# A change to a kernel

A Trainium2 kernel in Tile for eight cores. Each change is traced through the code before it is run; then its result is given, and at the end why.

## The inputs

From the reference program:

~~~python
kernel_name = 'mk_flamingo_gated_d1_seqx_r4_1efb4c'
~~~

The reference program's inputs, by name, type and shape, before any split over the cores:

~~~text
x: bfloat16 [8, 256, 512]
ctx_512: bfloat16 [8, 256, 128]
g_xattn: bfloat16 [1]
g_ffn: bfloat16 [1]
L0_xattn_q_norm_w: bfloat16 [512]
L0_xattn_k_norm_w: bfloat16 [128]
L0_xattn_w_out: bfloat16 [512, 512]
L0_ffn_A: bfloat16 [64, 16, 512]
L0_ffn_B: bfloat16 [64, 512, 16]
L0_ffn_W: bfloat16 [512, 512]
L0_ffn_bias: bfloat16 [512]
~~~

## The kernel

This version passes the check below.

~~~python
import math
import numpy as np
import ml_dtypes
import concourse.bass as bass
import concourse.tile as tile
from concourse import mybir
from concourse.libnrt import PhysicalAddress, get_dma_mask_from_physical, logical_to_physical_core_id
BF = mybir.dt.bfloat16
F32 = mybir.dt.float32
ALU = mybir.AluOpType
ACTF = mybir.ActivationFunctionType
AX = mybir.AxisListType
T = 256
C = 512
NT = 2
HD = 32
NEG = -1e30
def input_shard_spec():
    ax = ("core_a", "core_b", "hbm")
    return {"x": (ax, None, None), "ctx_512": (ax, None, None)}
def _consts():
    inv = 1.0 / 10000.0 ** (np.arange(0, HD, 2, dtype=np.float32) / HD)
    fr = np.outer(np.arange(T, dtype=np.float32), inv)
    emb = np.concatenate([fr, fr], -1)
    cos, sin = np.cos(emb), np.sin(emb)
    sgn = np.concatenate([-np.ones(16), np.ones(16)])
    sin = sin * sgn[None]
    cos = cos.reshape(NT, 128, HD).transpose(1, 0, 2).reshape(128, NT * HD)
    sin = sin.reshape(NT, 128, HD).transpose(1, 0, 2).reshape(128, NT * HD)
    p = np.arange(128)
    ident = np.eye(128)
    mq = np.where(p[None, :] > p[:, None], NEG, 0.0)
    mk = mq.T.copy()
    bd = (p[:, None] // 64 == p[None, :] // 64) / 16.0
    ff = (p[:, None] % 64 == np.arange(64)[None, :]) * 1.0
    ones = np.ones((128, 32))
    parts = dict(cos=cos, sin=sin, ident=ident, mq=mq, mk=mk, bd=bd, ff=ff, ones=ones)
    off, o = {}, 0
    for k, v in parts.items():
        off[k] = (o, v.shape[1])
        o += v.shape[1]
    arr = np.concatenate(list(parts.values()), 1).astype(ml_dtypes.bfloat16)
    return arr, off
def kernel(tc, ins, outs):
    nc = tc.nc
    x, ctx = ins["x"], ins["ctx_512"]
    wo_d, A_d, B_d, W_d = (ins[k][:] for k in ("L0_xattn_w_out", "L0_ffn_A", "L0_ffn_B", "L0_ffn_W"))
    out = outs[0][:]
    carr, coff = _consts()
    cdram = nc.inline_tensor(carr)
    X = mybir.AxisListType.X
    import contextlib
    with contextlib.ExitStack() as st:
        sb = st.enter_context(tc.sbuf_pool(name="sb", bufs=1))
        wk = st.enter_context(tc.sbuf_pool(name="wk", bufs=2))
        pt_pool = st.enter_context(tc.sbuf_pool(name="ptp", bufs=6))
        big = st.enter_context(tc.psum_pool(name="big", bufs=3))
        one = st.enter_context(tc.psum_pool(name="one", bufs=2))
        x_sb = sb.tile([128, NT, C], BF, name="x_sb")
        cst = sb.tile([128, carr.shape[1]], BF, name="cst")
        ctx_sb = sb.tile([128, NT, 128], BF, name="ctx_sb")
        qw = sb.tile([128, C], BF, name="qw")
        kw = sb.tile([128, 128], BF, name="kw")
        g2 = sb.tile([128, 2], BF, name="g2")
        bias_b = sb.tile([128, C], BF, name="bias_b")
        w_sb = sb.tile([128, 4, C], BF, name="w_sb")
        wo_sb = sb.tile([128, 4, C], BF, name="wo_sb")
        A_sb = sb.tile([128, 8, C], BF, name="A_sb")
        B_sb = sb.tile([128, 8200], BF, name="B_sb")
        nc.sync.dma_start(out=x_sb[:], in_=x[0].rearrange("(t p) c -> p t c", p=128))
        nc.sync.dma_start(out=ctx_sb[:], in_=ctx[0].rearrange("(t p) c -> p t c", p=128))
        nc.sync.dma_start(out=cst[:], in_=cdram[:, :])
        nc.scalar.dma_start(out=qw[:], in_=ins["L0_xattn_q_norm_w"][:].partition_broadcast(128))
        nc.scalar.dma_start(out=kw[:], in_=ins["L0_xattn_k_norm_w"][:].partition_broadcast(128))
        wo_nat = sb.tile([128, 4, C], BF, name="wo_nat")
        nc.sync.dma_start(out=wo_nat[:], in_=wo_d.rearrange("(a p) e -> p a e", p=128))
        nc.sync.dma_start(out=g2[:, 0:1], in_=ins["g_xattn"][:].partition_broadcast(128))
        nc.sync.dma_start(out=g2[:, 1:2], in_=ins["g_ffn"][:].partition_broadcast(128))
        Av = A_d.rearrange("a (rh r8) h -> rh a r8 h", rh=2)
        nc.sync.dma_start(out=A_sb[0:64], in_=Av[0])
        nc.sync.dma_start(out=A_sb[64:128], in_=Av[1])
        nc.sync.dma_start(out=w_sb[:], in_=W_d.rearrange("(a p) e -> p a e", p=128))
        nc.sync.dma_start(out=bias_b[:], in_=ins["L0_ffn_bias"][:].partition_broadcast(128))
        Bv = B_d.rearrange("a j r -> a (j r)")
        nc.gpsimd.dma_start(out=B_sb[0:64, 8:8200], in_=Bv)
        nc.gpsimd.dma_start(out=B_sb[64:128, 0:8192], in_=Bv)
        def cc(name):
            o, n = coff[name]
            return cst[:, o : o + n]
        ident, bd, ff, ones = cc("ident"), cc("bd"), cc("ff"), cc("ones")
        cosv = cc("cos").rearrange("p (t d) -> p t d", t=NT)
        sinv = cc("sin").rearrange("p (t d) -> p t d", t=NT)
        bcst = sb.tile([128, 2], F32, name="bcst")
        nc.vector.memset(bcst[:, 0:1], 1e-10)
        nc.vector.memset(bcst[:, 1:2], 1e-5)
        ssq = sb.tile([128, NT], F32, name="ssq")
        junk = sb.tile([128, 128], BF, name="junk")
        for t in range(NT):
            nc.scalar.activation(junk[:], ctx_sb[:, t, :], ACTF.Square, accum_out=ssq[:, t : t + 1])
        rk = sb.tile([128, NT], F32, name="rk")
        nc.scalar.activation(rk[:], ssq[:], ACTF.Ln, scale=1.0 / 128, bias=bcst[:, 1:2])
        nc.scalar.activation(rk[:], rk[:], ACTF.Exp, scale=-0.5)
        tg = sb.tile([128, 2], F32, name="tg")
        nc.scalar.activation(tg[:], g2[:], ACTF.Exp, scale=2.0)
        nc.vector.tensor_scalar(tg[:], tg[:], 1.0, None, ALU.add)
        nc.vector.reciprocal(tg[:], tg[:])
        nc.vector.tensor_scalar(tg[:], tg[:], -2.0, 1.0, ALU.mult, ALU.add)
        def bc(ap, shape):
            return ap.to_broadcast(shape) if hasattr(ap, "to_broadcast") else ap.broadcast_to(shape)
        def tables(w, nh, name):
            cw = sb.tile([128, NT, nh * HD], BF, name="c" + name)
            sw = sb.tile([128, NT, nh * HD], BF, name="s" + name)
            w3 = w.rearrange("p (h d) -> p h d", d=HD)
            w4 = w.rearrange("p (h s d) -> p h s d", s=2, d=16)
            for t in range(NT):
                nc.gpsimd.tensor_tensor(
                    cw[:, t, :].rearrange("p (h d) -> p h d", d=HD),
                    w3,
                    cosv[:, t, :].unsqueeze(1).broadcast_to([128, nh, HD]),
                    ALU.mult,
                )
                so = sw[:, t, :].rearrange("p (h s d) -> p h s d", s=2, d=16)
                for s in range(2):
                    nc.gpsimd.tensor_tensor(
                        so[:, :, s, :],
                        w4[:, :, 1 - s, :],
                        sinv[:, t, s * 16 : s * 16 + 16].unsqueeze(1).broadcast_to([128, nh, 16]),
                        ALU.mult,
                    )
            return cw, sw
        ckw, skw = tables(kw[:], 4, "kw")
        cqw, sqw = tables(qw[:], 16, "qw")
        kn = sb.tile([128, NT, 128], BF, name="kn")
        for t in range(NT):
            nc.vector.tensor_scalar(kn[:, t, :], ctx_sb[:, t, :], rk[:, t : t + 1], None, ALU.mult)
        k1 = sb.tile([128, NT, 128], BF, name="k1")
        k2 = sb.tile([128, NT, 128], BF, name="k2")
        kr = sb.tile([128, NT, 128], BF, name="kr")
        nc.vector.tensor_tensor(k1[:], kn[:], ckw[:], ALU.mult)
        for s in range(2):
            v = lambda a: a[:].rearrange("p t (h s d) -> p (t h) s d", s=2, d=16)
            nc.vector.tensor_tensor(v(k2)[:, :, s, :], v(kn)[:, :, 1 - s, :], v(skw)[:, :, s, :], ALU.mult)
        nc.vector.tensor_tensor(kr[:], k1[:], k2[:], ALU.add)
        kT = sb.tile([128, NT * 128], BF, name="kT")
        psk = one.tile([128, 1024], BF, name="tp")
        for t in range(NT):
            nc.tensor.transpose(psk[:, t * 128 : t * 128 + 128], kr[:, t, :], ident)
        nc.scalar.copy(kT[:], psk[:, 0:256])
        qT = sb.tile([128, NT, 4, 128], BF, name="qT")
        for t in range(NT):
            st6 = wk.tile([128, 6], F32, name="st6")
            mv_ = wk.tile([128, 2], F32, name="mv_")
            r = wk.tile([128, 1], F32, name="r")
            nc.vector.bn_stats(st6[:], x_sb[:, t, :])
            nc.vector.bn_aggr(mv_[:], st6[:])
            nc.scalar.activation(r[:], mv_[:, 1:2], ACTF.Ln, scale=1.0 + 1e-5, bias=bcst[:, 0:1])
            nc.scalar.activation(r[:], r[:], ACTF.Exp, scale=-0.5)
            q = wk.tile([128, C], BF, name="q")
            q1 = wk.tile([128, C], BF, name="q1")
            q2 = wk.tile([128, C], BF, name="q2")
            qr = wk.tile([128, C], BF, name="qr")
            nc.vector.tensor_scalar(q[:], x_sb[:, t, :], mv_[:, 0:1], r[:], ALU.subtract, ALU.mult)
            nc.vector.tensor_tensor(q1[:], q[:], cqw[:, t, :], ALU.mult)
            v = lambda a: a.rearrange("p (h s d) -> p h s d", s=2, d=16)
            for s in range(2):
                nc.vector.tensor_tensor(v(q2[:])[:, :, s, :], v(q[:])[:, :, 1 - s, :], v(sqw[:, t, :])[:, :, s, :], ALU.mult)
            vin = lambda a: a[:].rearrange("p (c n d) -> p c n d", c=4, n=4)
            vout = qr[:].rearrange("p (n c d) -> p c n d", c=4, n=4)
            nc.vector.tensor_tensor(vout, vin(q1), vin(q2), ALU.add)
            psq = one.tile([128, 1024], BF, name="tp")
            for n in range(4):
                nc.tensor.transpose(psq[:, n * 128 : n * 128 + 128], qr[:, n * 128 : n * 128 + 128], ident)
            nc.scalar.copy(qT[:, t].rearrange("p n q -> p (n q)"), psq[:, 0:512])
        for a in range(4):
            nc.gpsimd.tensor_copy(
                wo_sb[:, a, :].rearrange("p (n c d) -> p c n d", n=4, c=4),
                wo_nat[:, a, :].rearrange("p (c n d) -> p c n d", c=4, n=4),
            )
        woT = sb.tile([128, 4, C], BF, name="woT")
        for n2 in range(2):
            ps = one.tile([128, 1024], BF, name="tp")
            for k in range(2):
                n = n2 * 2 + k
                for jc in range(4):
                    src = wo_sb[:, jc, n * 128 : n * 128 + 128]
                    nc.tensor.transpose(ps[:, k * 512 + jc * 128 : k * 512 + jc * 128 + 128], src, ident)
            nc.scalar.activation(woT[:, n2 * 2 : n2 * 2 + 2, :].rearrange("p a b -> p (a b)"), ps[:], ACTF.Copy, scale=tg[:, 0:1])
        AT = sb.tile([128, 4, 8, 128], BF, name="AT")
        for hc in range(4):
            ps = one.tile([128, 1024], BF, name="tp")
            for r8 in range(8):
                nc.tensor.transpose(ps[:, r8 * 128 : r8 * 128 + 128], A_sb[:, r8, hc * 128 : hc * 128 + 128], ident)
            nc.vector.tensor_copy(AT[:, hc].rearrange("p a b -> p (a b)"), ps[:])
        WT = sb.tile([128, 4, C], BF, name="WT")
        for h2 in range(2):
            ps = one.tile([128, 1024], BF, name="tp")
            for k in range(2):
                hc = h2 * 2 + k
                for jc in range(4):
                    nc.tensor.transpose(ps[:, k * 512 + jc * 128 : k * 512 + jc * 128 + 128], w_sb[:, jc, hc * 128 : hc * 128 + 128], ident)
            nc.scalar.copy(WT[:, h2 * 2 : h2 * 2 + 2, :].rearrange("p a b -> p (a b)"), ps[:])
        tgb = sb.tile([128, C], F32, name="tgb")
        nc.gpsimd.tensor_scalar(tgb[:], bias_b[:], tg[:, 1:2], None, ALU.mult)
        mq4 = cc("mq").unsqueeze(1)
        mk4 = cc("mk").unsqueeze(1).broadcast_to([128, 4, 128])
        scale = 1.0 / math.sqrt(HD)
        mine = sb.tile([128, NT, C], BF, name="mine")
        nm = sb.tile([128, NT, 16], BF, name="nm")
        for t in range(NT):
            nk = (t + 1) * 128
            hb = 8 if t == 0 else 4
            for i in range(16 // hb):
                psA = big.tile([128, hb, nk], F32, name="big")
                for b in range(2):
                    m = hb // 2
                    nc.tensor.matmul(
                        psA[:, b * m : b * m + m, t * 128 : t * 128 + 128],
                        ident,
                        mq4.broadcast_to([128, m, 128]),
                        start=True,
                        stop=False,
                        skip_group_check=True,
                    )
                for h in range(hb):
                    c, n = divmod(i * hb + h, 4)
                    nc.tensor.matmul(
                        psA[:, h, :],
                        qT[32 * c : 32 * c + 32, t, n, :],
                        kT[32 * c : 32 * c + 32, 0:nk],
                        start=False,
                        stop=True,
                        skip_group_check=True,
                    )
                nc.vector.tensor_reduce(nm[:, t, i * hb : i * hb + hb], psA[:], X, ALU.max, negate=True)
            units = [(c, kt) for c in range(4) for kt in range(t + 1)]
            pts = {}
            for u in range(0, len(units), 2):
                psS = big.tile([128, 2, 4, 128], F32, name="big")
                PT = pt_pool.tile([128, 2, 4, 128], BF, name="PT")
                for k in range(2):
                    c, kt = units[u + k]
                    nc.tensor.matmul(psS[:, k], kT[32 * c : 32 * c + 32, kt * 128 : kt * 128 + 128], qT[32 * c : 32 * c + 32, t, :, :], start=True, stop=False, skip_group_check=True)
                    if kt == t:
                        nc.tensor.matmul(psS[:, k], ident, mk4, start=False, stop=False, skip_group_check=True)
                    for n in range(4):
                        nc.tensor.matmul(psS[:, k, n, :], nm[:, t, c * 4 + n : c * 4 + n + 1].broadcast_to([128, 128]), ident, start=False, stop=True, skip_group_check=True)
                    pts[c, kt] = PT[:, k].rearrange("p n q -> p (n q)")
                nc.scalar.activation(PT[:].rearrange("p a n q -> p (a n q)"), psS[:].rearrange("p a n q -> p (a n q)"), ACTF.Exp, scale=scale)
            psO = big.tile([128, 2, 512], F32, name="big")
            for c in range(4):
                for kt in range(t + 1):
                    for w in range(2):
                        lhs = ctx_sb[:, kt, 32 * c : 32 * c + 32] if w == 0 else ones
                        nc.tensor.matmul(psO[32 * c : 32 * c + 32, w, :], lhs, pts[c, kt], start=kt == 0, stop=kt == t, skip_group_check=True, tile_position=(0, 32 * c))
            rs = wk.tile([128, 512], F32, name="rs")
            nc.scalar.activation(rs[:], psO[:, 1, :], ACTF.Ln)
            nc.scalar.activation(rs[:], rs[:], ACTF.Exp, scale=-1.0)
            OT = wk.tile([128, 4, 128], BF, name="OT")
            nc.vector.tensor_tensor(OT[:].rearrange("p n q -> p (n q)"), psO[:, 0, :], rs[:], ALU.mult)
            psX = one.tile([128, 512], F32, name="tp")
            for n in range(4):
                nc.tensor.matmul(psX[:], OT[:, n, :], woT[:, n, :], start=n == 0, stop=n == 3)
            x2 = wk.tile([128, C], F32, name="x2")
            s2 = wk.tile([128, 1], F32, name="s2")
            nc.vector.scalar_tensor_tensor(x2[:], psX[:], 1.0, x_sb[:, t, :], ALU.mult, ALU.add, accum_out=s2[:])
            xc = wk.tile([128, C], BF, name="xc")
            nc.vector.tensor_scalar(xc[:], x2[:], 512.0, s2[:], ALU.mult, ALU.subtract)
            x2b = wk.tile([128, C], F32, name="x2b")
            nc.gpsimd.tensor_tensor(x2b[:], x2[:], tgb[:], ALU.add)
            r2 = wk.tile([128, 1], F32, name="r2")
            junk2 = wk.tile([128, C], BF, name="junk2")
            nc.scalar.activation(junk2[:], xc[:], ACTF.Square, scale=1.0 / 512, accum_out=r2[:])
            nc.scalar.activation(r2[:], r2[:], ACTF.Ln, scale=1.0 / 512, bias=bcst[:, 1:2])
            nc.scalar.activation(r2[:], r2[:], ACTF.Exp, scale=-0.5)
            nc.vector.tensor_scalar(r2[:], r2[:], tg[:, 1:2], 1.0 / 512, ALU.mult, ALU.mult)
            psx = one.tile([128, 1024], BF, name="tp")
            for hc in range(4):
                nc.tensor.transpose(psx[:, hc * 128 : hc * 128 + 128], xc[:, hc * 128 : hc * 128 + 128], ident)
            xT = wk.tile([128, 4, 128], BF, name="xT")
            nc.vector.tensor_copy(xT[:].rearrange("p a b -> p (a b)"), psx[:, 0:512])
            psV = big.tile([128, 8, 128], F32, name="big")
            for r8 in range(8):
                for hc in range(4):
                    nc.tensor.matmul(psV[:, r8, :], AT[:, hc, r8, :], xT[:, hc, :], start=hc == 0, stop=hc == 3)
            sq = wk.tile([128, 8, 128], BF, name="sq")
            nc.scalar.activation(sq[:].rearrange("p a b -> p (a b)"), psV[:].rearrange("p a b -> p (a b)"), ACTF.Square, scale=1.0 / 512)
            psN = one.tile([128, 64], F32, name="tp")
            for r8 in range(8):
                nc.tensor.matmul(psN[:], sq[:, r8, :], ff, start=r8 == 0, stop=r8 == 7)
            top = wk.tile([128, 8], F32, name="top")
            nc.vector.max(top[:], psN[:])
            mask = wk.tile([128, 2, 64], BF, name="mask")
            nc.vector.tensor_scalar(mask[:], psN[:].unsqueeze(1).broadcast_to([128, 2, 64]), top[:, 3:4], None, ALU.is_ge)
            psM = one.tile([128, 128], F32, name="tp")
            nc.tensor.matmul(psM[:], mask[:].rearrange("p a b -> p (a b)"), ident)
            mE = wk.tile([128, 128], BF, name="mE")
            nc.vector.tensor_copy(mE[:], psM[:])
            mE8 = mE[:].unsqueeze(1).broadcast_to([128, 8, 128])
            mv = wk.tile([128, 8, 128], BF, name="mv")
            nc.vector.tensor_tensor(mv[:], psV[:], mE8, ALU.mult)
            psE = big.tile([128, 8, 128], F32, name="big")
            for k in range(2):
                nc.tensor.matmul(psE[:, k * 4 : k * 4 + 4, :], bd, mv[:, k * 4 : k * 4 + 4, :])
            u = wk.tile([128, 8, 128], BF, name="u")
            nc.vector.tensor_tensor(u[:], psE[:], mE8, ALU.mult)
            psF = one.tile([128, 512], F32, name="tp")
            for hc in range(4):
                nc.tensor.matmul(psF[:], xT[:, hc, :], WT[:, hc, :], start=hc == 0, stop=False)
            Bs = B_sb[:, 8:8200].rearrange("p (j r) -> p j r", r=16)
            for r8 in range(8):
                nc.tensor.matmul(psF[:], u[:, r8, :], Bs[:, :, r8], start=False, stop=r8 == 7)
            nc.vector.scalar_tensor_tensor(mine[:, t, :], psF[:], r2[:], x2b[:], ALU.mult, ALU.add)
        recv = sb.tile([128, 8, NT, C], BF, name="recv")
        outv = out.rearrange("r (t p) c -> p r t c", p=128)
        with tc.collective(replica_groups=[list(range(8))], shared_outs=[recv[:]], sems=1) as col:
            for arm in tc.SwitchCoreId([mybir.EngineType.Pool], n=128):
                rank = arm.logical % 8
                dst_phys = logical_to_physical_core_id(arm.logical - rank, arm.node_id_4, trn_type="TRN2")
                pa = PhysicalAddress.from_phys(dst_phys, node_id=arm.node_id_4)
                mask_ = get_dma_mask_from_physical(arm.pa.phys, dst_phys)
                if rank != 0:
                    eng = [e for e in range(16) if mask_ >> e & 1]
                    col.remote_dma(recv[:, rank], mine[:], remote_sem=col.sems[0], pid=pa.pnc, routing_id=pa.rid, dma_engine_mask=sum(1 << e for e in eng[:8]))
                else:
                    col.wait_entry_barrier(synchronizes=[recv[:]])
                    col.wait_inc(col.sems[0], 7 * 8, acquire=[recv[:]])
                    nc.gpsimd.dma_start(out=outv[:, 1:8], in_=recv[:, 1:8])
                    nc.gpsimd.dma_start(out=outv[:, 0], in_=mine[:])
~~~

## The check

Each version is built for the chip and then run in the instruction-level simulator with its race detector on. The run must end, and the outputs must be finite and agree with the reference within bounds. A version can fail by a data race, a semaphore race, a deadlock, NaN or inf, wrong values, a read of memory that it has not written, or a refusal by the build. The simulator fills memory that was never written with NaN and refuses most reads of bytes that still belong to an earlier tile. Tile gives a tile its slot at its first write; tiles of one tag take their slots in the order in which the code first writes them, while other ready work may be reordered; a deadlock over slots is found when the kernel is built.

## Change 1, to the kernel above

~~~diff
--- before.py
+++ after.py
@@ -1,3 +1,4 @@
+import contextlib
 import math
 import numpy as np
 import ml_dtypes
@@ -9,12 +10,12 @@
 F32 = mybir.dt.float32
 ALU = mybir.AluOpType
 ACTF = mybir.ActivationFunctionType
-AX = mybir.AxisListType
+ENG = mybir.EngineType
 T = 256
 C = 512
 NT = 2
 HD = 32
-NEG = -1e30
+EPS = 1e-5
 def input_shard_spec():
     ax = ("core_a", "core_b", "hbm")
     return {"x": (ax, None, None), "ctx_512": (ax, None, None)}
@@ -29,12 +30,9 @@
     sin = sin.reshape(NT, 128, HD).transpose(1, 0, 2).reshape(128, NT * HD)
     p = np.arange(128)
     ident = np.eye(128)
-    mq = np.where(p[None, :] > p[:, None], NEG, 0.0)
-    mk = mq.T.copy()
     bd = (p[:, None] // 64 == p[None, :] // 64) / 16.0
     ff = (p[:, None] % 64 == np.arange(64)[None, :]) * 1.0
-    ones = np.ones((128, 32))
-    parts = dict(cos=cos, sin=sin, ident=ident, mq=mq, mk=mk, bd=bd, ff=ff, ones=ones)
+    parts = dict(cos=cos, sin=sin, ident=ident, bd=bd, ff=ff)
     off, o = {}, 0
     for k, v in parts.items():
         off[k] = (o, v.shape[1])
@@ -48,14 +46,11 @@
     out = outs[0][:]
     carr, coff = _consts()
     cdram = nc.inline_tensor(carr)
-    X = mybir.AxisListType.X
-    import contextlib
     with contextlib.ExitStack() as st:
         sb = st.enter_context(tc.sbuf_pool(name="sb", bufs=1))
         wk = st.enter_context(tc.sbuf_pool(name="wk", bufs=2))
-        pt_pool = st.enter_context(tc.sbuf_pool(name="ptp", bufs=6))
-        big = st.enter_context(tc.psum_pool(name="big", bufs=3))
-        one = st.enter_context(tc.psum_pool(name="one", bufs=2))
+        big = st.enter_context(tc.psum_pool(name="big", bufs=2))
+        one = st.enter_context(tc.psum_pool(name="one", bufs=4))
         x_sb = sb.tile([128, NT, C], BF, name="x_sb")
         cst = sb.tile([128, carr.shape[1]], BF, name="cst")
         ctx_sb = sb.tile([128, NT, 128], BF, name="ctx_sb")
@@ -67,199 +62,191 @@
         wo_sb = sb.tile([128, 4, C], BF, name="wo_sb")
         A_sb = sb.tile([128, 8, C], BF, name="A_sb")
         B_sb = sb.tile([128, 8200], BF, name="B_sb")
-        nc.sync.dma_start(out=x_sb[:], in_=x[0].rearrange("(t p) c -> p t c", p=128))
+        mine = [sb.tile([128, C], BF, name=f"mine{t}") for t in range(NT)]
+        recv = [sb.tile([128, 8, C], BF, name=f"recv{t}") for t in range(NT)]
+        outv = out.rearrange("r (t p) c -> p r t c", p=128)
+        st.enter_context(tc.manual_schedule())
+        xv = x[0].rearrange("(t p) c -> p t c", p=128)
         nc.sync.dma_start(out=ctx_sb[:], in_=ctx[0].rearrange("(t p) c -> p t c", p=128))
-        nc.sync.dma_start(out=cst[:], in_=cdram[:, :])
-        nc.scalar.dma_start(out=qw[:], in_=ins["L0_xattn_q_norm_w"][:].partition_broadcast(128))
+        nc.scalar.dma_start(out=cst[:], in_=cdram[:, :])
+        nc.sync.dma_start(out=x_sb[:, 0], in_=xv[:, 0])
         nc.scalar.dma_start(out=kw[:], in_=ins["L0_xattn_k_norm_w"][:].partition_broadcast(128))
-        wo_nat = sb.tile([128, 4, C], BF, name="wo_nat")
-        nc.sync.dma_start(out=wo_nat[:], in_=wo_d.rearrange("(a p) e -> p a e", p=128))
-        nc.sync.dma_start(out=g2[:, 0:1], in_=ins["g_xattn"][:].partition_broadcast(128))
-        nc.sync.dma_start(out=g2[:, 1:2], in_=ins["g_ffn"][:].partition_broadcast(128))
+        nc.sync.dma_start(out=qw[:], in_=ins["L0_xattn_q_norm_w"][:].partition_broadcast(128))
+        nc.scalar.dma_start(out=g2[:, 0:1], in_=ins["g_xattn"][:].partition_broadcast(128))
+        nc.sync.dma_start(out=x_sb[:, 1], in_=xv[:, 1])
+        nc.sync.dma_start(out=wo_sb[:], in_=wo_d.rearrange("(a p) e -> p a e", p=128))
         Av = A_d.rearrange("a (rh r8) h -> rh a r8 h", rh=2)
         nc.sync.dma_start(out=A_sb[0:64], in_=Av[0])
         nc.sync.dma_start(out=A_sb[64:128], in_=Av[1])
+        nc.sync.dma_start(out=g2[:, 1:2], in_=ins["g_ffn"][:].partition_broadcast(128))
         nc.sync.dma_start(out=w_sb[:], in_=W_d.rearrange("(a p) e -> p a e", p=128))
         nc.sync.dma_start(out=bias_b[:], in_=ins["L0_ffn_bias"][:].partition_broadcast(128))
         Bv = B_d.rearrange("a j r -> a (j r)")
-        nc.gpsimd.dma_start(out=B_sb[0:64, 8:8200], in_=Bv)
-        nc.gpsimd.dma_start(out=B_sb[64:128, 0:8192], in_=Bv)
+        nc.sync.dma_start(out=B_sb[0:64, 8:8200], in_=Bv)
+        nc.sync.dma_start(out=B_sb[64:128, 0:8192], in_=Bv)
         def cc(name):
             o, n = coff[name]
             return cst[:, o : o + n]
-        ident, bd, ff, ones = cc("ident"), cc("bd"), cc("ff"), cc("ones")
+        ident, bd, ff = cc("ident"), cc("bd"), cc("ff")
         cosv = cc("cos").rearrange("p (t d) -> p t d", t=NT)
         sinv = cc("sin").rearrange("p (t d) -> p t d", t=NT)
-        bcst = sb.tile([128, 2], F32, name="bcst")
-        nc.vector.memset(bcst[:, 0:1], 1e-10)
-        nc.vector.memset(bcst[:, 1:2], 1e-5)
+        nc.scalar.preload_act_table_set("exp_and_others")
+        npw = sb.tile([128, 3], F32, name="npw")
+        nc.gpsimd.memset(npw[:, 0:2], -0.5)
+        nc.gpsimd.memset(npw[:, 2:3], -1.0)
+        def rsqrt(dst, src, a, b):
+            nc.gpsimd.tensor_scalar(dst, src, a, b, ALU.mult, ALU.add)
+            nc.gpsimd.tensor_tensor(dst, dst, npw[:, 0 : dst.shape[1]], ALU.pow)
+        krz = sb.tile([128, NT, 4, 128], BF, name="krz")
+        vau = sb.tile([128, NT, 4, 34], BF, name="vau")
+        nc.gpsimd.memset(krz[:], 0.0)
+        nc.gpsimd.memset(vau[:, :, :, 32:34], 1.0)
+        def flat(ap):
+            n = len(ap.shape)
+            return ap if n == 2 else ap.rearrange("p a b -> p (a b)") if n == 3 else ap.rearrange("p a b c -> p (a b c)")
         ssq = sb.tile([128, NT], F32, name="ssq")
         junk = sb.tile([128, 128], BF, name="junk")
+        rk = sb.tile([128, NT], F32, name="rk")
         for t in range(NT):
             nc.scalar.activation(junk[:], ctx_sb[:, t, :], ACTF.Square, accum_out=ssq[:, t : t + 1])
-        rk = sb.tile([128, NT], F32, name="rk")
-        nc.scalar.activation(rk[:], ssq[:], ACTF.Ln, scale=1.0 / 128, bias=bcst[:, 1:2])
-        nc.scalar.activation(rk[:], rk[:], ACTF.Exp, scale=-0.5)
-        tg = sb.tile([128, 2], F32, name="tg")
-        nc.scalar.activation(tg[:], g2[:], ACTF.Exp, scale=2.0)
-        nc.vector.tensor_scalar(tg[:], tg[:], 1.0, None, ALU.add)
-        nc.vector.reciprocal(tg[:], tg[:])
-        nc.vector.tensor_scalar(tg[:], tg[:], -2.0, 1.0, ALU.mult, ALU.add)
-        def bc(ap, shape):
-            return ap.to_broadcast(shape) if hasattr(ap, "to_broadcast") else ap.broadcast_to(shape)
-        def tables(w, nh, name):
-            cw = sb.tile([128, NT, nh * HD], BF, name="c" + name)
-            sw = sb.tile([128, NT, nh * HD], BF, name="s" + name)
-            w3 = w.rearrange("p (h d) -> p h d", d=HD)
-            w4 = w.rearrange("p (h s d) -> p h s d", s=2, d=16)
-            for t in range(NT):
-                nc.gpsimd.tensor_tensor(
-                    cw[:, t, :].rearrange("p (h d) -> p h d", d=HD),
-                    w3,
-                    cosv[:, t, :].unsqueeze(1).broadcast_to([128, nh, HD]),
-                    ALU.mult,
+        rsqrt(rk[:], ssq[:], 1.0 / 128, EPS)
+        SC = 1.0 / math.sqrt(HD)
+        def rot(dst, src, sn, nh):
+            v = lambda a: a.rearrange("p h (s d) -> p h s d", s=2)
+            for s in range(2):
+                nc.vector.tensor_tensor(
+                    v(dst)[:, :, s, :], v(src)[:, :, 1 - s, :], sn[:, s * 16 : s * 16 + 16].unsqueeze(1).broadcast_to([128, nh, 16]), ALU.mult
                 )
-                so = sw[:, t, :].rearrange("p (h s d) -> p h s d", s=2, d=16)
-                for s in range(2):
-                    nc.gpsimd.tensor_tensor(
-                        so[:, :, s, :],
-                        w4[:, :, 1 - s, :],
-                        sinv[:, t, s * 16 : s * 16 + 16].unsqueeze(1).broadcast_to([128, nh, 16]),
-                        ALU.mult,
-                    )
-            return cw, sw
-        ckw, skw = tables(kw[:], 4, "kw")
-        cqw, sqw = tables(qw[:], 16, "qw")
-        kn = sb.tile([128, NT, 128], BF, name="kn")
-        for t in range(NT):
-            nc.vector.tensor_scalar(kn[:, t, :], ctx_sb[:, t, :], rk[:, t : t + 1], None, ALU.mult)
-        k1 = sb.tile([128, NT, 128], BF, name="k1")
-        k2 = sb.tile([128, NT, 128], BF, name="k2")
-        kr = sb.tile([128, NT, 128], BF, name="kr")
-        nc.vector.tensor_tensor(k1[:], kn[:], ckw[:], ALU.mult)
-        for s in range(2):
-            v = lambda a: a[:].rearrange("p t (h s d) -> p (t h) s d", s=2, d=16)
-            nc.vector.tensor_tensor(v(k2)[:, :, s, :], v(kn)[:, :, 1 - s, :], v(skw)[:, :, s, :], ALU.mult)
-        nc.vector.tensor_tensor(kr[:], k1[:], k2[:], ALU.add)
-        kT = sb.tile([128, NT * 128], BF, name="kT")
-        psk = one.tile([128, 1024], BF, name="tp")
-        for t in range(NT):
-            nc.tensor.transpose(psk[:, t * 128 : t * 128 + 128], kr[:, t, :], ident)
-        nc.scalar.copy(kT[:], psk[:, 0:256])
+        kn = sb.tile([128, NT, 4, 32], BF, name="kn")
+        k1 = sb.tile([128, NT, 4, 32], BF, name="k1")
+        k2 = sb.tile([128, NT, 4, 32], BF, name="k2")
+        kTz = sb.tile([128, NT, 4, 128], BF, name="kTz")
+        def k_path():
+            for t in range(NT):
+                nc.vector.scalar_tensor_tensor(
+                    kn[:, t].rearrange("p a b -> p (a b)"), ctx_sb[:, t, :], rk[:, t : t + 1], kw[:], ALU.mult, ALU.mult
+                )
+            nc.vector.tensor_tensor(k1[:], kn[:], cosv.unsqueeze(2).broadcast_to([128, NT, 4, HD]), ALU.mult)
+            for t in range(NT):
+                rot(k2[:, t], kn[:, t], sinv[:, t], 4)
+            for t in range(NT):
+                kout = krz[:, t].rearrange("p a b -> p (a b)")
+                kout = bass_diag(kout)
+                nc.vector.tensor_tensor(kout, k1[:, t], k2[:, t], ALU.add)
+        def bass_diag(ap):
+            return ap_diag(ap)
+        def ap_diag(ap):
+            v = ap.rearrange("p (x d) -> p x d", d=32)
+            return v[:, 0:16:5, :]
+        def k_T():
+            ps = one.tile([128, 1024], BF, name="tp")
+            for t in range(NT):
+                for c in range(4):
+                    nc.tensor.transpose(ps[:, (t * 4 + c) * 128 : (t * 4 + c) * 128 + 128], krz[:, t, c, :], ident)
+            for t in range(NT):
+                nc.scalar.copy(kTz[:, t].rearrange("p a b -> p (a b)"), ps[:, t * 512 : t * 512 + 512])
         qT = sb.tile([128, NT, 4, 128], BF, name="qT")
-        for t in range(NT):
+        qr_ = {}
+        def q_path(t):
             st6 = wk.tile([128, 6], F32, name="st6")
             mv_ = wk.tile([128, 2], F32, name="mv_")
             r = wk.tile([128, 1], F32, name="r")
             nc.vector.bn_stats(st6[:], x_sb[:, t, :])
             nc.vector.bn_aggr(mv_[:], st6[:])
-            nc.scalar.activation(r[:], mv_[:, 1:2], ACTF.Ln, scale=1.0 + 1e-5, bias=bcst[:, 0:1])
-            nc.scalar.activation(r[:], r[:], ACTF.Exp, scale=-0.5)
-            q = wk.tile([128, C], BF, name="q")
-            q1 = wk.tile([128, C], BF, name="q1")
-            q2 = wk.tile([128, C], BF, name="q2")
+            rsqrt(r[:], mv_[:, 1:2], 1.0 + EPS, EPS * EPS)
+            q = wk.tile([128, 16, HD], BF, name="q")
+            qn = wk.tile([128, 16, HD], BF, name="qn")
+            q1 = wk.tile([128, 16, HD], BF, name="q1")
+            q2 = wk.tile([128, 16, HD], BF, name="q2")
             qr = wk.tile([128, C], BF, name="qr")
-            nc.vector.tensor_scalar(q[:], x_sb[:, t, :], mv_[:, 0:1], r[:], ALU.subtract, ALU.mult)
-            nc.vector.tensor_tensor(q1[:], q[:], cqw[:, t, :], ALU.mult)
-            v = lambda a: a.rearrange("p (h s d) -> p h s d", s=2, d=16)
-            for s in range(2):
-                nc.vector.tensor_tensor(v(q2[:])[:, :, s, :], v(q[:])[:, :, 1 - s, :], v(sqw[:, t, :])[:, :, s, :], ALU.mult)
-            vin = lambda a: a[:].rearrange("p (c n d) -> p c n d", c=4, n=4)
+            f = lambda a: a[:].rearrange("p h d -> p (h d)")
+            nc.vector.tensor_scalar(f(q), x_sb[:, t, :], mv_[:, 0:1], r[:], ALU.subtract, ALU.mult)
+            nc.vector.tensor_tensor(f(qn), f(q), qw[:], ALU.mult)
+            nc.vector.tensor_tensor(q1[:], qn[:], cosv[:, t, :].unsqueeze(1).broadcast_to([128, 16, HD]), ALU.mult)
+            rot(q2[:], qn[:], sinv[:, t], 16)
+            vin = lambda a: a[:].rearrange("p (c n) d -> p c n d", c=4)
             vout = qr[:].rearrange("p (n c d) -> p c n d", c=4, n=4)
             nc.vector.tensor_tensor(vout, vin(q1), vin(q2), ALU.add)
-            psq = one.tile([128, 1024], BF, name="tp")
+            qr_[t] = qr
+        def q_T(t):
+            ps = one.tile([128, 1024], BF, name="tp")
             for n in range(4):
-                nc.tensor.transpose(psq[:, n * 128 : n * 128 + 128], qr[:, n * 128 : n * 128 + 128], ident)
-            nc.scalar.copy(qT[:, t].rearrange("p n q -> p (n q)"), psq[:, 0:512])
-        for a in range(4):
-            nc.gpsimd.tensor_copy(
-                wo_sb[:, a, :].rearrange("p (n c d) -> p c n d", n=4, c=4),
-                wo_nat[:, a, :].rearrange("p (c n d) -> p c n d", c=4, n=4),
-            )
+                nc.tensor.transpose(ps[:, n * 128 : n * 128 + 128], qr_[t][:, n * 128 : n * 128 + 128], ident)
+            nc.scalar.copy(qT[:, t].rearrange("p n q -> p (n q)"), ps[:, 0:512])
+        tg = sb.tile([128, 2], F32, name="tg")
+        def tanh_g(i):
+            s = tg[:, i : i + 1]
+            nc.scalar.activation(s, g2[:, i : i + 1], ACTF.Exp, scale=2.0)
+            nc.gpsimd.tensor_scalar(s, s, 1.0, None, ALU.add)
+            nc.gpsimd.tensor_tensor(s, s, npw[:, 2:3], ALU.pow)
+            nc.gpsimd.tensor_scalar(s, s, -2.0, 1.0, ALU.mult, ALU.add)
         woT = sb.tile([128, 4, C], BF, name="woT")
-        for n2 in range(2):
-            ps = one.tile([128, 1024], BF, name="tp")
-            for k in range(2):
-                n = n2 * 2 + k
+        AT = sb.tile([128, 4, 8, 128], BF, name="AT")
+        WT = sb.tile([128, 4, C], BF, name="WT")
+        tgb = sb.tile([128, C], F32, name="tgb")
+        def tr_sq(src, k2, evac):
+            ps = one.tile([128, 1024], BF, name="tp")
+            for k in range(2):
                 for jc in range(4):
-                    src = wo_sb[:, jc, n * 128 : n * 128 + 128]
-                    nc.tensor.transpose(ps[:, k * 512 + jc * 128 : k * 512 + jc * 128 + 128], src, ident)
-            nc.scalar.activation(woT[:, n2 * 2 : n2 * 2 + 2, :].rearrange("p a b -> p (a b)"), ps[:], ACTF.Copy, scale=tg[:, 0:1])
-        AT = sb.tile([128, 4, 8, 128], BF, name="AT")
-        for hc in range(4):
+                    nc.tensor.transpose(
+                        ps[:, k * 512 + jc * 128 : k * 512 + jc * 128 + 128], src[:, jc, (k2 * 2 + k) * 128 : (k2 * 2 + k) * 128 + 128], ident
+                    )
+            evac(ps)
+        def wo_T(k2):
+            def evac(ps):
+                nc.scalar.activation(woT[:, k2 * 2 : k2 * 2 + 2, :].rearrange("p a b -> p (a b)"), ps[:], ACTF.Copy, scale=tg[:, 0:1])
+            tr_sq(wo_sb, k2, evac)
+        def W_T(k2):
+            tr_sq(w_sb, k2, lambda ps: nc.vector.tensor_copy(WT[:, k2 * 2 : k2 * 2 + 2, :].rearrange("p a b -> p (a b)"), ps[:]))
+        def A_T(hc, eng):
             ps = one.tile([128, 1024], BF, name="tp")
             for r8 in range(8):
                 nc.tensor.transpose(ps[:, r8 * 128 : r8 * 128 + 128], A_sb[:, r8, hc * 128 : hc * 128 + 128], ident)
-            nc.vector.tensor_copy(AT[:, hc].rearrange("p a b -> p (a b)"), ps[:])
-        WT = sb.tile([128, 4, C], BF, name="WT")
-        for h2 in range(2):
-            ps = one.tile([128, 1024], BF, name="tp")
-            for k in range(2):
-                hc = h2 * 2 + k
-                for jc in range(4):
-                    nc.tensor.transpose(ps[:, k * 512 + jc * 128 : k * 512 + jc * 128 + 128], w_sb[:, jc, hc * 128 : hc * 128 + 128], ident)
-            nc.scalar.copy(WT[:, h2 * 2 : h2 * 2 + 2, :].rearrange("p a b -> p (a b)"), ps[:])
-        tgb = sb.tile([128, C], F32, name="tgb")
-        nc.gpsimd.tensor_scalar(tgb[:], bias_b[:], tg[:, 1:2], None, ALU.mult)
-        mq4 = cc("mq").unsqueeze(1)
-        mk4 = cc("mk").unsqueeze(1).broadcast_to([128, 4, 128])
-        scale = 1.0 / math.sqrt(HD)
-        mine = sb.tile([128, NT, C], BF, name="mine")
-        nm = sb.tile([128, NT, 16], BF, name="nm")
-        for t in range(NT):
-            nk = (t + 1) * 128
-            hb = 8 if t == 0 else 4
-            for i in range(16 // hb):
-                psA = big.tile([128, hb, nk], F32, name="big")
-                for b in range(2):
-                    m = hb // 2
+            dst = AT[:, hc].rearrange("p a b -> p (a b)")
+            if eng == "v":
+                nc.vector.tensor_copy(dst, ps[:])
+            else:
+                nc.scalar.copy(dst, ps[:])
+        PT = sb.tile([128, 3, 4, 4, 128], BF, name="PT")
+        def S_pair(t, kt, cp):
+            u = t + kt
+            ps = big.tile([128, 2, 512], F32, name="big")
+            for k in range(2):
+                c = cp * 2 + k
+                nc.tensor.matmul(ps[:, k], kTz[:, kt, c, :], qT[:, t, :, :], start=True, stop=True)
+            dst = PT[:, u, cp * 2 : cp * 2 + 2]
+            nc.scalar.activation(dst.rearrange("p a n q -> p (a n q)"), flat(ps[:]), ACTF.Exp, scale=SC)
+            if kt == t:
+                for k in range(2):
+                    d = PT[:, u, cp * 2 + k]
+                    nc.gpsimd.affine_select(d, d, [[0, 4], [1, 128]], ALU.is_ge, 0.0, base=0, channel_multiplier=-1)
+        X_ = {}
+        def PV(t):
+            pso = [one.tile([128, 8, 64], F32, name="tp") for _ in range(2)]
+            for h in range(16):
+                c, n = divmod(h, 4)
+                for kt in range(t + 1):
                     nc.tensor.matmul(
-                        psA[:, b * m : b * m + m, t * 128 : t * 128 + 128],
-                        ident,
-                        mq4.broadcast_to([128, m, 128]),
-                        start=True,
-                        stop=False,
-                        skip_group_check=True,
+                        pso[h // 8][:, h % 8, 0:33], PT[:, t + kt, c, n, :], vau[:, kt, c, 0:33], start=kt == 0, stop=kt == t, skip_group_check=True
                     )
-                for h in range(hb):
-                    c, n = divmod(i * hb + h, 4)
-                    nc.tensor.matmul(
-                        psA[:, h, :],
-                        qT[32 * c : 32 * c + 32, t, n, :],
-                        kT[32 * c : 32 * c + 32, 0:nk],
-                        start=False,
-                        stop=True,
-                        skip_group_check=True,
-                    )
-                nc.vector.tensor_reduce(nm[:, t, i * hb : i * hb + hb], psA[:], X, ALU.max, negate=True)
-            units = [(c, kt) for c in range(4) for kt in range(t + 1)]
-            pts = {}
-            for u in range(0, len(units), 2):
-                psS = big.tile([128, 2, 4, 128], F32, name="big")
-                PT = pt_pool.tile([128, 2, 4, 128], BF, name="PT")
-                for k in range(2):
-                    c, kt = units[u + k]
-                    nc.tensor.matmul(psS[:, k], kT[32 * c : 32 * c + 32, kt * 128 : kt * 128 + 128], qT[32 * c : 32 * c + 32, t, :, :], start=True, stop=False, skip_group_check=True)
-                    if kt == t:
-                        nc.tensor.matmul(psS[:, k], ident, mk4, start=False, stop=False, skip_group_check=True)
-                    for n in range(4):
-                        nc.tensor.matmul(psS[:, k, n, :], nm[:, t, c * 4 + n : c * 4 + n + 1].broadcast_to([128, 128]), ident, start=False, stop=True, skip_group_check=True)
-                    pts[c, kt] = PT[:, k].rearrange("p n q -> p (n q)")
-                nc.scalar.activation(PT[:].rearrange("p a n q -> p (a n q)"), psS[:].rearrange("p a n q -> p (a n q)"), ACTF.Exp, scale=scale)
-            psO = big.tile([128, 2, 512], F32, name="big")
-            for c in range(4):
-                for kt in range(t + 1):
-                    for w in range(2):
-                        lhs = ctx_sb[:, kt, 32 * c : 32 * c + 32] if w == 0 else ones
-                        nc.tensor.matmul(psO[32 * c : 32 * c + 32, w, :], lhs, pts[c, kt], start=kt == 0, stop=kt == t, skip_group_check=True, tile_position=(0, 32 * c))
-            rs = wk.tile([128, 512], F32, name="rs")
-            nc.scalar.activation(rs[:], psO[:, 1, :], ACTF.Ln)
-            nc.scalar.activation(rs[:], rs[:], ACTF.Exp, scale=-1.0)
+            O = wk.tile([128, 16, HD], BF, name="O")
+            rs = wk.tile([128, 16, 1], F32, name="rs")
+            for b in range(2):
+                nc.vector.reciprocal(rs[:, b * 8 : b * 8 + 8], pso[b][:, :, 32:33])
+                nc.vector.tensor_tensor(
+                    O[:, b * 8 : b * 8 + 8, :], pso[b][:, :, 0:32], rs[:, b * 8 : b * 8 + 8].broadcast_to([128, 8, HD]), ALU.mult
+                )
+            ps = one.tile([128, 1024], BF, name="tp")
+            for i in range(4):
+                nc.tensor.transpose(ps[:, i * 128 : i * 128 + 128], O[:, i * 4 : i * 4 + 4, :].rearrange("p h d -> p (h d)"), ident)
             OT = wk.tile([128, 4, 128], BF, name="OT")
-            nc.vector.tensor_tensor(OT[:].rearrange("p n q -> p (n q)"), psO[:, 0, :], rs[:], ALU.mult)
+            nc.scalar.copy(flat(OT[:]), ps[:, 0:512])
+            X_[t] = dict(OT=OT)
+        def outproj(t):
+            d = X_[t]
             psX = one.tile([128, 512], F32, name="tp")
-            for n in range(4):
-                nc.tensor.matmul(psX[:], OT[:, n, :], woT[:, n, :], start=n == 0, stop=n == 3)
+            for i in range(4):
+                nc.tensor.matmul(psX[:], d["OT"][:, i, :], woT[:, i, :], start=i == 0, stop=i == 3)
             x2 = wk.tile([128, C], F32, name="x2")
             s2 = wk.tile([128, 1], F32, name="s2")
             nc.vector.scalar_tensor_tensor(x2[:], psX[:], 1.0, x_sb[:, t, :], ALU.mult, ALU.add, accum_out=s2[:])
@@ -267,62 +254,131 @@
             nc.vector.tensor_scalar(xc[:], x2[:], 512.0, s2[:], ALU.mult, ALU.subtract)
             x2b = wk.tile([128, C], F32, name="x2b")
             nc.gpsimd.tensor_tensor(x2b[:], x2[:], tgb[:], ALU.add)
+            ps = one.tile([128, 1024], BF, name="tp")
+            for hc in range(4):
+                nc.tensor.transpose(ps[:, hc * 128 : hc * 128 + 128], xc[:, hc * 128 : hc * 128 + 128], ident)
+            xT = wk.tile([128, 4, 128], BF, name="xT")
+            nc.vector.tensor_copy(flat(xT[:]), ps[:, 0:512])
+            d.update(x2b=x2b, xT=xT, xc=xc)
+        def r2_path(t):
+            d = X_[t]
             r2 = wk.tile([128, 1], F32, name="r2")
             junk2 = wk.tile([128, C], BF, name="junk2")
-            nc.scalar.activation(junk2[:], xc[:], ACTF.Square, scale=1.0 / 512, accum_out=r2[:])
-            nc.scalar.activation(r2[:], r2[:], ACTF.Ln, scale=1.0 / 512, bias=bcst[:, 1:2])
-            nc.scalar.activation(r2[:], r2[:], ACTF.Exp, scale=-0.5)
-            nc.vector.tensor_scalar(r2[:], r2[:], tg[:, 1:2], 1.0 / 512, ALU.mult, ALU.mult)
-            psx = one.tile([128, 1024], BF, name="tp")
-            for hc in range(4):
-                nc.tensor.transpose(psx[:, hc * 128 : hc * 128 + 128], xc[:, hc * 128 : hc * 128 + 128], ident)
-            xT = wk.tile([128, 4, 128], BF, name="xT")
-            nc.vector.tensor_copy(xT[:].rearrange("p a b -> p (a b)"), psx[:, 0:512])
+            nc.scalar.activation(junk2[:], d["xc"][:], ACTF.Square, scale=1.0 / 512, accum_out=r2[:])
+            rsqrt(r2[:], r2[:], 1.0 / 512, EPS)
+            nc.gpsimd.tensor_scalar(r2[:], r2[:], 1.0 / 512, tg[:, 1:2], ALU.mult, ALU.mult)
+            d["r2"] = r2
+        def vecs(t):
+            d = X_[t]
             psV = big.tile([128, 8, 128], F32, name="big")
+            sq = wk.tile([128, 8, 128], BF, name="sq")
+            vb = wk.tile([128, 8, 128], BF, name="vb")
             for r8 in range(8):
                 for hc in range(4):
-                    nc.tensor.matmul(psV[:, r8, :], AT[:, hc, r8, :], xT[:, hc, :], start=hc == 0, stop=hc == 3)
-            sq = wk.tile([128, 8, 128], BF, name="sq")
-            nc.scalar.activation(sq[:].rearrange("p a b -> p (a b)"), psV[:].rearrange("p a b -> p (a b)"), ACTF.Square, scale=1.0 / 512)
+                    nc.tensor.matmul(psV[:, r8, :], AT[:, hc, r8, :], d["xT"][:, hc, :], start=hc == 0, stop=hc == 3, skip_group_check=True)
+                if r8 % 4 == 3:
+                    g = slice(r8 - 3, r8 + 1)
+                    nc.scalar.activation(flat(sq[:, g]), flat(psV[:, g]), ACTF.Square, scale=1.0 / 512)
+            nc.scalar.copy(flat(vb[:]), flat(psV[:]))
+            d.update(sq=sq, vb=vb)
+        def route(t):
+            d = X_[t]
             psN = one.tile([128, 64], F32, name="tp")
             for r8 in range(8):
-                nc.tensor.matmul(psN[:], sq[:, r8, :], ff, start=r8 == 0, stop=r8 == 7)
+                nc.tensor.matmul(psN[:], d["sq"][:, r8, :], ff, start=r8 == 0, stop=r8 == 7)
             top = wk.tile([128, 8], F32, name="top")
             nc.vector.max(top[:], psN[:])
             mask = wk.tile([128, 2, 64], BF, name="mask")
             nc.vector.tensor_scalar(mask[:], psN[:].unsqueeze(1).broadcast_to([128, 2, 64]), top[:, 3:4], None, ALU.is_ge)
-            psM = one.tile([128, 128], F32, name="tp")
-            nc.tensor.matmul(psM[:], mask[:].rearrange("p a b -> p (a b)"), ident)
+            psM = one.tile([128, 128], BF, name="tp")
+            nc.tensor.transpose(psM[:], mask[:].rearrange("p a b -> p (a b)"), ident)
             mE = wk.tile([128, 128], BF, name="mE")
             nc.vector.tensor_copy(mE[:], psM[:])
-            mE8 = mE[:].unsqueeze(1).broadcast_to([128, 8, 128])
+            d["mE"] = mE
             mv = wk.tile([128, 8, 128], BF, name="mv")
-            nc.vector.tensor_tensor(mv[:], psV[:], mE8, ALU.mult)
-            psE = big.tile([128, 8, 128], F32, name="big")
-            for k in range(2):
-                nc.tensor.matmul(psE[:, k * 4 : k * 4 + 4, :], bd, mv[:, k * 4 : k * 4 + 4, :])
-            u = wk.tile([128, 8, 128], BF, name="u")
-            nc.vector.tensor_tensor(u[:], psE[:], mE8, ALU.mult)
+            for k in range(2):
+                g = slice(k * 4, k * 4 + 4)
+                nc.vector.tensor_tensor(mv[:, g], d["vb"][:, g], mE[:].unsqueeze(1).broadcast_to([128, 4, 128]), ALU.mult)
+            d["mv"] = mv
+        def base(t):
+            d = X_[t]
             psF = one.tile([128, 512], F32, name="tp")
             for hc in range(4):
-                nc.tensor.matmul(psF[:], xT[:, hc, :], WT[:, hc, :], start=hc == 0, stop=False)
-            Bs = B_sb[:, 8:8200].rearrange("p (j r) -> p j r", r=16)
+                nc.tensor.matmul(psF[:], d["xT"][:, hc, :], WT[:, hc, :], start=hc == 0, stop=False)
+            d["psF"] = psF
+        Bs = B_sb[:, 8:8200].rearrange("p (j r) -> p j r", r=16)
+        def delta(t):
+            d = X_[t]
+            psE = big.tile([128, 8, 128], F32, name="big")
+            u = wk.tile([128, 8, 128], BF, name="u")
+            for k in range(2):
+                g = slice(k * 4, k * 4 + 4)
+                nc.tensor.matmul(psE[:, g, :], bd, d["mv"][:, g, :])
+            for k in range(2):
+                g = slice(k * 4, k * 4 + 4)
+                nc.vector.tensor_tensor(u[:, g], psE[:, g], d["mE"][:].unsqueeze(1).broadcast_to([128, 4, 128]), ALU.mult)
             for r8 in range(8):
-                nc.tensor.matmul(psF[:], u[:, r8, :], Bs[:, :, r8], start=False, stop=r8 == 7)
-            nc.vector.scalar_tensor_tensor(mine[:, t, :], psF[:], r2[:], x2b[:], ALU.mult, ALU.add)
-        recv = sb.tile([128, 8, NT, C], BF, name="recv")
-        outv = out.rearrange("r (t p) c -> p r t c", p=128)
-        with tc.collective(replica_groups=[list(range(8))], shared_outs=[recv[:]], sems=1) as col:
-            for arm in tc.SwitchCoreId([mybir.EngineType.Pool], n=128):
+                nc.tensor.matmul(d["psF"][:], u[:, r8, :], Bs[:, :, r8], start=False, stop=r8 == 7)
+        def final(t):
+            d = X_[t]
+            nc.vector.scalar_tensor_tensor(mine[t][:], d["psF"][:], d["r2"][:], d["x2b"][:], ALU.mult, ALU.add)
+        def send(col, t):
+            for arm in tc.SwitchCoreId([ENG.Pool, ENG.SP], n=128):
                 rank = arm.logical % 8
                 dst_phys = logical_to_physical_core_id(arm.logical - rank, arm.node_id_4, trn_type="TRN2")
                 pa = PhysicalAddress.from_phys(dst_phys, node_id=arm.node_id_4)
                 mask_ = get_dma_mask_from_physical(arm.pa.phys, dst_phys)
                 if rank != 0:
                     eng = [e for e in range(16) if mask_ >> e & 1]
-                    col.remote_dma(recv[:, rank], mine[:], remote_sem=col.sems[0], pid=pa.pnc, routing_id=pa.rid, dma_engine_mask=sum(1 << e for e in eng[:8]))
+                    col.remote_dma(
+                        recv[t][:, rank], mine[t][:], remote_sem=col.sems[t], pid=pa.pnc, routing_id=pa.rid, dma_engine_mask=sum(1 << e for e in eng[:8])
+                    )
                 else:
-                    col.wait_entry_barrier(synchronizes=[recv[:]])
-                    col.wait_inc(col.sems[0], 7 * 8, acquire=[recv[:]])
-                    nc.gpsimd.dma_start(out=outv[:, 1:8], in_=recv[:, 1:8])
-                    nc.gpsimd.dma_start(out=outv[:, 0], in_=mine[:])
+                    col.wait_entry_barrier(synchronizes=[recv[t][:]])
+                    nc.sync.dma_start(out=outv[:, 0, t], in_=mine[t][:])
+                    col.wait_inc(col.sems[t], 7 * 8, acquire=[recv[t][:]])
+                    nc.sync.dma_start(out=outv[:, 1:8, t], in_=recv[t][:, 1:8])
+        with tc.collective(replica_groups=[list(range(8))], shared_outs=[r[:] for r in recv], sems=2) as col:
+            k_path()
+            for t in range(NT):
+                nc.gpsimd.tensor_copy(vau[:, t, :, 0:32], ctx_sb[:, t, :].rearrange("p (c d) -> p c d", d=HD))
+            q_path(0)
+            k_T()
+            q_T(0)
+            tanh_g(0)
+            S_pair(0, 0, 0)
+            q_path(1)
+            S_pair(0, 0, 1)
+            q_T(1)
+            wo_T(0)
+            wo_T(1)
+            PV(0)
+            S_pair(1, 0, 0)
+            S_pair(1, 0, 1)
+            A_T(0, "v")
+            A_T(1, "v")
+            outproj(0)
+            A_T(2, "v")
+            A_T(3, "v")
+            tanh_g(1)
+            nc.gpsimd.tensor_scalar(tgb[:], bias_b[:], tg[:, 1:2], None, ALU.mult)
+            S_pair(1, 1, 0)
+            vecs(0)
+            S_pair(1, 1, 1)
+            W_T(0)
+            W_T(1)
+            r2_path(0)
+            route(0)
+            PV(1)
+            base(0)
+            outproj(1)
+            delta(0)
+            final(0)
+            vecs(1)
+            r2_path(1)
+            send(col, 0)
+            base(1)
+            route(1)
+            delta(1)
+            final(1)
+            send(col, 1)
~~~

### Trace

1. Hunks in order.
 - Imports and constants: `AX` and `NEG` go, `ENG` and `EPS` come; `mq`, `mk` and `ones` leave the constant array.
 - Pools: `ptp` dropped, `big` 3 to 2 slots, `one` 2 to 4 slots.
 - Tiles: `mine` and `recv` become two tiles each; `tc.manual_schedule()` is entered; loads are reordered onto sync and scalar; `wo_sb` is loaded directly.
 - New tiles `npw`, `krz`, `vau`, `kTz`, `PT`; Ln/Exp rsqrt becomes a GpSimd `pow`.
 - The K, Q, transpose, score, PV and FFN code becomes functions. Max subtraction is gone; masking becomes `affine_select`.
 - The collective now wraps everything, with `sems=2` and two `send` calls, followed by a hand-written call order.

2. PSUM. `big` tiles `[128, 2, 512]` and `[128, 8, 128]` F32 are 4096 bytes, two banks; two slots take four banks. The `one` tiles are at most 2048 bytes, one bank; four slots take four. The total is eight of eight banks. SBUF growth is `PT` at 3\*4\*4\*128\*2 = 12288 bytes plus tiles of a few KiB, against dropped tables, `wo_nat` and the six-slot `ptp` pool; no sum is needed.

3. K layout. `v[:, 0:16:5, :]` on `[128, 16, 32]` picks x = 0, 5, 10, 15, four blocks. Block 5c is inside `krz[:, t, c, :]` at column 32c, since x = 4c + c. The rest comes from `nc.gpsimd.memset(krz[:], 0.0)`. After the transpose, rows 32c to 32c+31 hold K for head c and the rest are zero, so a full 128-row contraction with `qT` selects head c. `k_T` fills (t\*4+c)\*128, last 896 to 1023, exactly the tile. This closes.

4. Q and output layout. `qr` is in (n c d) order, so `qT[:, t, n]` has rows 32c+d. PV writes head h = 4c+n at `O[:, h]`, the natural order (c n d), and `wo_sb` is now in natural order too. Dropping the permuting copy is consistent.

5. Masking. `affine_select(d, d, [[0, 4], [1, 128]], ALU.is_ge, 0.0, base=0, channel_multiplier=-1)` gives q - p per element and keeps q >= k. The in-place operand is in SBUF, so GpSimd can reach it. `PT` slots are u = t + kt = 0, 1, 2, distinct for (0,0), (1,0), (1,1). Each is written before `PV(0)` and `PV(1)` respectively.

6. PV banks. Does `start=kt == 0` for each head in one bank harm an earlier head? The Trainium skill states that a first matmul clears the written bits, not data, over the whole bank. With kt innermost, head h runs kt=0 then kt=1 before head h+1 starts, so no open group loses its bits. Columns 0:33 are written per head; reads take 0:32 and 32:33. `vau` columns 32:34 are memset to 1.0 and 0:32 are copied from `ctx_sb` before `PV`. This closes.

7. Slots of `tp`. The longest-held tile is `psF` of `base(0)`, live until `final(0)`. Between come `psX` and `ps` of `outproj(1)`, each evacuated within that function. `base(1)` is held over `psN` and `psM` of `route(1)`. `PV` holds two `pso`, then `ps`. At most three are needed at once, so four slots suffice. `big`: `vecs(0)` is copied to `vb` by ScalarE, so `psV` is freed before `delta`. No cycle is visible.

8. Semaphores. `send(col, 0)` uses `col.sems[0]` and `recv[0]`; `send(col, 1)` uses `col.sems[1]` and `recv[1]`. Each waits for 7\*8 = 56, seven senders with eight engines each, matching the old constant. No sharing between the two rounds.

9. Operands. `npw[:, 0:2]` is -0.5 for width-2 `rk`, `npw[:, 0:1]` for width 1, and `npw[:, 2:3]` is -1 for the reciprocal in `tanh_g`. All GpSimd operands are SBUF. Whether that engine's `pow` is accepted by the builder is not shown by any printed line. `psM` as a BF transpose target of 128 columns is even and unit-step, so the pairwise write in PSUM lands right.

10. First writes against first reads in the call order. `tg[:, 0:1]`: `tanh_g(0)` precedes `wo_T(0)`. `woT`: `wo_T(0)`, `wo_T(1)` precede `outproj(0)`. `AT`: `A_T(0)` to `A_T(3)` precede `vecs(0)`. `WT`: `W_T` precedes `base(0)`. `tg[:, 1:2]`: `tanh_g(1)` precedes `r2_path(0)`.

11. `tgb`: who writes it before its first read? The only write is `nc.gpsimd.tensor_scalar(tgb[:], bias_b[:], tg[:, 1:2], None, ALU.mult)`, in the body after `A_T(3, "v")` and `tanh_g(1)`. The read is inside `outproj`: `nc.gpsimd.tensor_tensor(x2b[:], x2[:], tgb[:], ALU.add)`. The body runs `outproj(0)`, then `A_T(2, "v")`, `A_T(3, "v")`, `tanh_g(1)`, then the write. Functions emit when called, so the read of `tgb` for t=0 is emitted ahead of its only writer.

12. Could scheduling repair that? Dependencies come from program order: a read traced before a write makes the write wait for the read, not the reverse. Both are on GpSimd besides, and its queue is strict FIFO by the Trainium skill. `tgb` has bufs=1 and its own name, so there is no earlier write of those bytes under that name, and no slot before the first write. `outproj(1)` comes after the write and is sound; only t=0 fails. In the old code the write stood ahead of the loop over t.

13. Consequence. The `x2b` for t=0 is formed from a tile never written. If it ran on, NaN fill would reach `mine[0]` through `final(0)`, but the unwritten read itself comes first. No earlier certain fault was found; the `pow` operand stays an unseen builder matter.

14. Weighing: layout, PSUM groups, slots and both semaphores close. The read of `tgb` in `outproj(0)` is before its writer on every schedule, so the forecast is a failure by a read of unwritten memory, ahead of any NaN in the output.

Verdict before the run: it reads memory that it has not written, or goes out of bounds (chance of passing: 3 in 100).

### Result

The version read memory that it had not written, or went out of bounds.

~~~text
concourse.bass_interp.WorkerFailure: Worker process crashed during simulation: 1 (exit code 1), 2 (exit code 1), 3 (exit code 1), 4 (exit code 1), 5 (exit code 1), 6 (exit code 1), 7 (exit code 1), 8 (exit code 1)
Worker 1 raised RuntimeError: Attempt to read data for sbuf tensor tgb_163 (id: 36) accessed memory that's uninitialized
(The other workers' errors are in this exception's `raised`, and on stderr.)
~~~

## Trying a fix

Step 11 found this fault: the uninitialized sbuf tensor `tgb_163` is its `tgb`, read by `outproj(0)` before its only write. A repair must put that write first, and `tanh_g(1)` ahead of it, because the write reads `tg[:, 1:2]`.

~~~diff
--- before.py
+++ after.py
@@ -358,9 +358,9 @@
             A_T(0, "v")
             A_T(1, "v")
+            tanh_g(1)
+            nc.gpsimd.tensor_scalar(tgb[:], bias_b[:], tg[:, 1:2], None, ALU.mult)
             outproj(0)
             A_T(2, "v")
             A_T(3, "v")
-            tanh_g(1)
-            nc.gpsimd.tensor_scalar(tgb[:], bias_b[:], tg[:, 1:2], None, ALU.mult)
             S_pair(1, 1, 0)
             vecs(0)
~~~

Both calls of `outproj` now follow the write of `tgb`, whose inputs `bias_b` and `g2` are loaded at the top. No tile, slot or semaphore count changes, and the moved lines use no PSUM, so no new wait cycle appears. What remains is what the early stop hid: the numerics of `pow` and of the scores without max subtraction, and the two entry-barrier waits of the split collective. The code shows no fault there. Chance of passing: 85 in 100.

The patched version passed the check.

The run confirms that the write of `tgb` ahead of `outproj(0)` is enough, and that the `pow`, the scores without max subtraction and both sends pass the check; the patched version was not run on a chip. The patch cures the fault and keeps the whole change except the late place of `tanh_g(1)`: the `x2b` sum of t=0 now waits for `g2` and `bias_b`. The code also allows both lines right after `tanh_g(0)`.

## Why change 1 failed

The rule comes from the code: a tile that the core's own instructions fill, like `tgb`, must be written before the first read of it is emitted. Dependencies follow code order, so a later write waits for the read, never the reverse. In the kernel before the change the write of `tgb` stood ahead of the loop over t, and that position protected the read.

A chip would be harmed too (not run): both instructions are on GpSimd in the wrong order, so the t=0 sum would take whatever bytes SBUF held, and `final(0)` would carry them into `mine[0]` and the output.

The trace in hindsight. The forecast made from the trace was right. Step 11 decided it by matching the one writer of `tgb` with the call order; step 12 ruled out help from the scheduler.

Step 12 holds. The Trainium skill's GPSIMD Engine Reference says that consecutive Pool instructions are no barrier between Q7 cores, but each core takes its own 16 partitions of both `tgb` instructions in order, so the read still comes before the write. Code order alone already decides the finding.

Step 1 is false in "now wraps everything": the loads, the memsets and the `rk` statistics are emitted before the collective opens. Nothing in the verdict rests on it.

The `pow` operand left open in step 9 built and ran in the patched version.

To carry over. When straight-line code is split into functions called in a hand-written order, list for each tile a function reads the call or statement that writes it, and check that this is emitted before the first call, including tiles written between calls.
